# A change to a kernel

A Trainium2 kernel in raw Bass. Each change is traced through the code before it is run; then its result is given, and at the end why.

## The inputs

The reference program's inputs, by name, type and shape:

~~~text
x: float32 [8, 256, 128]
cond_8: float32 [8, 8]
L0_cond_weight: float32 [8, 128, 128]
L0_cond_mask: float32 [128, 128]
L0_cond_bias: float32 [128]
L0_ffn_gate_w: float32 [128, 8]
L0_ffn_Wg: float32 [8, 128, 352]
L0_ffn_Wu: float32 [8, 128, 352]
L0_ffn_Wd: float32 [8, 352, 128]
L0_ffn_Sg: float32 [128, 176]
L0_ffn_Su: float32 [128, 176]
L0_ffn_Sd: float32 [176, 128]
L1_cond_skill_gate: float32 [8, 128, 512]
L1_cond_skill_up: float32 [8, 128, 512]
L1_cond_skill_down: float32 [8, 512, 128]
L1_cond_shared_gate: float32 [128, 512]
L1_cond_shared_up: float32 [128, 512]
L1_cond_shared_down: float32 [512, 128]
L1_ffn_in_proj_w: float32 [384, 128]
L1_ffn_in_proj_b: float32 [384]
L1_ffn_out_proj_w: float32 [128, 128]
L1_ffn_out_proj_b: float32 [128]
L1_ffn_ln1_g: float32 [128]
L1_ffn_ln1_b: float32 [128]
L1_ffn_ln2_g: float32 [128]
L1_ffn_ln2_b: float32 [128]
L1_ffn_wg: float32 [128, 8]
L1_ffn_w1: float32 [8, 128, 512]
L1_ffn_b1: float32 [8, 512]
L1_ffn_w2: float32 [8, 512, 128]
L1_ffn_b2: float32 [8, 128]
~~~

## The kernel

This version passes the check below. Parts that the changes do not touch are left out, as marked.

~~~python
from contextlib import ExitStack
import concourse.bass as bass
from concourse import mybir
import numpy as np
ALU = mybir.AluOpType
ACT = mybir.ActivationFunctionType
AX = mybir.AxisListType
F32 = mybir.dt.float32
F32R = mybir.dt.float32r
F16 = mybir.dt.float16
BF16 = mybir.dt.bfloat16
I32 = mybir.dt.int32
U32 = mybir.dt.uint32
P = 128
B, N, D = 8, 256, 128
T = B * N
NT = T // P
E = 8
F0 = 352
FS = 176
SC = FS // 2
F1 = 512
C1 = F1 // P
C2 = 512 // P
H, HD = 4, 32
G, GN = 16, 16
CAP = T // E
SLOT_TILES = 2 * T // P + E
BIG = 3.0e38
EPS = 1e-5
SKILL_SCALE = 1.0 / 12.0
BLK = 4
NB = NT // BLK
CONST = {}
# ... lines 35 to 40 left out
CONST_W = _at
# ... lines 42 to 45 left out
    def put(name, a):
        c[:, CONST[name][0]:CONST[name][1]] = a
# ... lines 48 to 62 left out
def block_kernel(nc, xT_d, x_d, cond_d, cw_d, cmask_d, cbias_d, vecs_d, const_d, gate_d, wgu_d, wd_d,
                 sgu_d, sd_d, wexp_d, wsh_d, w1_d, w2_d, b1_d, b2_d, wqkv_d, wo_d, bqkv_d, wg_d, cols1_d, out_d):
    with ExitStack() as ctx:
        def sb(name, shape, dt=F32):
            return ctx.enter_context(nc.sbuf_tensor(name, shape, dt))
        def sem(name):
            return ctx.enter_context(nc.semaphore(name))
        bank = [ctx.enter_context(nc.psum_tensor(f"bank{i}", [P, 512], F32)) for i in range(8)]
        row_bank = [bank[i] for i in (2, 3, 6, 7)]
        h0_rows = nc.dram_tensor("h0_rows", [T, D], F32, kind="Internal").ap()
        y_rows = nc.dram_tensor("y_rows", [SLOT_TILES * P, D], F32, kind="Internal").ap()
        x1_rows = nc.dram_tensor("x1_rows", [T, D], F32, kind="Internal").ap()
        xT = sb("xT", [P, T])
        y_bc = sb("y_bc", [P, B * E])
        cw = sb("cw", [P, 2, E, P])
        cmask = sb("cmask", [P, P])
        cbias = sb("cbias", [P, 1])
        vecs = sb("vecs", [P, 7, P])
        cbias_bc, bv_bc, bo_bc, g1_bc, n1_bc, g2_bc, n2_bc = (vecs[:, i, :] for i in range(7))
        const = sb("const", [P, CONST_W])
        gate_w = sb("gate_w", [P, E])
        sgu = sb("sgu", [P, 2 * FS])
# ... lines 85 to 94 left out
        def K(name):
            return const[:, CONST[name][0]:CONST[name][1]]
        wbt = sb("wbt", [P, B, P])
        h0T = sb("h0T", [P, T])
# ... lines 99 to 117 left out
        Q = sb("Q", [P, NT, E])
# ... lines 119 to 134 left out
        sgl = sb("sgl", [SC, 2, 512])
        sul = cw[0:SC, 0].rearrange("p e d -> p (e d)").rearrange("p (a n) -> p a n", a=2)
        sdn = h0r[:, 0:2 * BLK]
        acts = sb("acts", [P, 4, 512])
# ... lines 139 to 177 left out
        def batches(buffer):
            return buffer.rearrange("p (a j d) -> p a j d", a=2, j=BLK)
# ... lines 180 to 192 left out
        shift1 = sb("shift1", [P, 2, BLK])
        y1T = cw[:, :, :, :].rearrange("p a e d -> p (a e) d")
        lg1 = lg
        e1 = lgb
# ... lines 197 to 210 left out
        with ExitStack() as tiles_ctx:
            wgu = tiles_ctx.enter_context(nc.sbuf_tensor("wgu", [P, E * 2 * F0], F32))
            wd = tiles_ctx.enter_context(nc.sbuf_tensor("wd", [P, E, 3, D], F32))
        with ExitStack() as gemma_ctx:
            w_hi, w_lo = ([gemma_ctx.enter_context(nc.sbuf_tensor(f"w_{part}{k}", [P, 2 * F1], F32R)) for k in range(3)]
                          for part in ("hi", "lo"))
            x1T_hi, x1T_lo = (gemma_ctx.enter_context(nc.sbuf_tensor(f"x1T_{part}", [P, 2, N], F32R))
# ... lines 218 to 223 left out
        s_dve = sem("dve_chain")
        s_wb, s_h0p, s_r0p, s_h0, s_h0r, s_h0st, s_lgp = (
            sem(n) for n in ("cond_weights", "h0T_product", "h0_rows_product", "h0T_ready",
                             "h0_rows_ready", "h0_rows_stored", "logits_product"))
# ... lines 228 to 279 left out
        def _(sp):
            sp.dma_start(y_bc[:], cond_d.rearrange("b e -> (b e)").partition_broadcast(P)).then_inc(s_cond, 16)
            sp.dma_start(cw[:, 0], cw_d).then_inc(s_cond, 16)
            sp.dma_start(cmask[:], cmask_d).then_inc(s_cond, 16)
            sp.dma_start(cbias[:], cbias_d).then_inc(s_cond, 16)
            sp.dma_start(vecs[:], vecs_d.partition_broadcast(P)).then_inc(s_cond, 16)
            sp.dma_start(xT[:], xT_d).then_inc(s_xT, 16)
            sp.dma_start(gate_w[:], gate_d).then_inc(s_gate, 16)
            sp.dma_start(const[:], const_d).then_inc(s_const, 16)
            sp.dma_start(sgu[:], sgu_d).then_inc(s_sh, 16)
            sp.dma_start(sd[:], sd_d).then_inc(s_sh, 16)
# ... lines 291 to 293 left out
            for blk in range(NB):
                sp.wait_ge(s_h0r, blk + 1)
                sp.dma_start(h0_rows[512 * blk:512 * blk + 512, :].rearrange("(t p) d -> p t d", p=P),
                             h0r[:, BLK * blk:BLK * blk + BLK, :]).then_inc(s_h0st, 16)
# ... lines 298 to 316 left out
            def store_x1(b, par):
                sp.wait_ge(s_x1, b + 1)
                sp.dma_start(x1_rows[bass.ds(b * N, N), :].rearrange("(t p) d -> p t d", p=P),
                             x1t[:, par]).then_inc(s_x1st, 16)
            def load_gate_up(b, k):
                e = sp.value_load(cix[0:1, k, bass.ds(b, 1)], min_val=0, max_val=E - 1)
                sp.wait_ge(s_wlo[k], b)
                sp.dma_start(wk[k][:, 0:2 * F1], wexp_d[bass.ds(e, 1), :, 0:2 * F1].rearrange("a p n -> (a p) n")).then_inc(s_wk[k], 16)
            def load_down(b, k):
                e = sp.value_load(cix[0:1, k, bass.ds(b, 1)], min_val=0, max_val=E - 1)
                sp.wait_ge(s_dn, b * 6 - 6 + 2 * (k + 1))
                sp.dma_start(wk[k][:, 2 * F1:], wexp_d[bass.ds(e, 1), :, 2 * F1:].rearrange("a p n -> (a p) n")).then_inc(s_wd[k], 16)
            def row_traffic(b, par):
                load_gate_up(b, 0)
                load_gate_up(b, 1)
                load_down(b, 0)
                store_x1(b, par)
                load_down(b, 1)
# ... lines 335 to 358 left out
            nc.gpsimd.tensor_copy(before_b[:], K("before")).then_inc(s_castb, 1)
# ... lines 360 to 365 left out
            def shared_xs(blk):
                pool.wait_ge(s_sde, blk + 1)
                t = xs[:, BLK * blk:BLK * blk + BLK]
                nc.gpsimd.tensor_tensor(t, sdn[:, BLK * (blk % 2):BLK * (blk % 2) + BLK], t, ALU.add).then_inc(s_xs, 1)
# ... lines 370 to 412 left out
            def link(ins):
                chain[0] += 1
                ins.then_inc(s_pool, 1)
                pool.wait_ge(s_pool, chain[0])
            def newton_steps(q):
                w, z, v = rs1[:, q % 2], newton[:, q % 2], var_e[:, q % 2]
                for _ in range(3):
                    link(nc.gpsimd.tensor_tensor(z, w, w, ALU.mult))
                    link(nc.gpsimd.tensor_tensor(z, z, v, ALU.mult))
                    link(nc.gpsimd.tensor_scalar(z, z, -0.5, 1.5, ALU.mult, ALU.add))
                    link(nc.gpsimd.tensor_tensor(w, w, z, ALU.mult))
            def rows(vec):
                return vec.unsqueeze(1).broadcast_to([P, BLK, D])
            def scale_and_shift(q):
                newton_steps(q)
                link(nc.gpsimd.tensor_tensor(shift1[:, q % 2], mv1[:, q % 2, :, 0], rs1[:, q % 2], ALU.mult))
                return nc.gpsimd.tensor_scalar(shift1[:, q % 2], shift1[:, q % 2], -1.0, None, ALU.mult)
# ... lines 430 to 433 left out
                    pool.wait_ge(s_x1g, 16 * B)
                    nc.gpsimd.tensor_tensor(x1g[:], x1g[:], n2_bc.unsqueeze(1).broadcast_to([P, G, D]), ALU.add).then_inc(s_xb, 1)
            for g in range(1, G, 2):
                pool.wait_ge(s_part, E // 2 * (g + 1))
                t = part[:, g % 4 - 1:g % 4 + 1]
                link(nc.gpsimd.tensor_tensor(t[:, :, 0:2], t[:, :, 0:2], t[:, :, 2:4], ALU.add))
                nc.gpsimd.tensor_tensor(t[:, :, 0], t[:, :, 0], t[:, :, 1], ALU.add).then_inc(s_psum, 1)
                if g in (BLK + 1, 2 * BLK + 1, G - 1):
                    q = min(g // BLK - 1, NB - 2)
                    pool.wait_ge(s_seed2, q + 1)
                    scale_and_shift(q).then_inc(s_rs2, 1)
                if g % BLK == 3 and g > BLK:
                    q = g // BLK - 1
                    pool.wait_ge(s_nr2, BLK * (q + 1))
                    link(nc.gpsimd.tensor_tensor(nrg2[:, q % 2], nrm2[:, q % 2], rows(g2_bc), ALU.mult))
                    if q == 0:
                        pool.wait_ge(s_xb, 1)
                    if q >= 2:
                        pool.wait_ge(s_fst[q % 2], 16 * BLK * (q // 2))
                    nc.gpsimd.tensor_tensor(fin[:, q % 2], nrg2[:, q % 2], x1g[:, BLK * q:BLK * q + BLK], ALU.add).then_inc(s_fo, 1)
        @block.scalar
        def _(act):
            act.wait_ge(s_cond, 80)
            for blk in range(NB):
                act.wait_ge(s_h0p, blk + 1)
                nc.scalar.activation(h0T[:, 512 * blk:512 * blk + 512], bank[blk % 2][:], ACT.Identity,
                                     bias=cbias[:]).then_inc(s_h0, 1)
            act.wait_ge(s_cd, 1)
            nc.scalar.activation(ce[:], cd[:], ACT.Exp).then_inc(s_ce, 1)
            def shared_down_copy(blk):
                act.wait_ge(s_sdp, blk + 1)
                if blk >= 2:
                    act.wait_ge(s_xs, blk - 1)
                nc.scalar.activation(sdn[:, BLK * (blk % 2):BLK * (blk % 2) + BLK],
                                     bank[5][:].rearrange("p (t d) -> p t d", t=BLK), ACT.Copy).then_inc(s_sde, 1)
            for n in range(2 * NB):
                act.wait_ge(s_sgp, n + 1)
                if n >= 2:
                    act.wait_ge(s_sact, n - 1)
                nc.scalar.activation(sgl[:, n % 2], bank[n % 2][0:SC, :], ACT.Silu).then_inc(s_ssl, 1)
                nc.scalar.activation(sul[:, n % 2], bank[2 + n % 2][0:SC, :], ACT.Copy).then_inc(s_ssu, 1)
                if n == 3:
                    act.wait_ge(s_h0st, 16 * NB)
                if n % 2 and n > 1:
                    shared_down_copy(n // 2 - 1)
            act.wait_ge(s_dlt, 1)
            nc.scalar.activation(edl[:], dlt[:], ACT.Exp).then_inc(s_edl, 1)
            shared_down_copy(NB - 1)
            nc.scalar.activation(warm[:], cbias[:], ACT.Silu)
            def silu(j, r, ring):
                act.wait_ge(s_G, j + 1)
                if ring:
                    act.wait_ge(s_hm, j - 1)
                nc.scalar.activation(slu[:, r], bank[2 * r][:, 0:F0], ACT.Silu).then_inc(s_sl, 1)
            def hidT_copy(j, r, ring):
                act.wait_ge(s_H, j + 1)
                if ring:
                    act.wait_ge(s_D, j - 1)
                nc.scalar.activation(hidT[:, r], bank[4 + r][:, 0:3 * P], ACT.Copy).then_inc(s_he, 1)
            silu(0, 0, False)
            silu(1, 1, False)
            hidT_copy(0, 0, False)
            silu(2, 0, True)
            hidT_copy(1, 1, False)
            silu(3, 1, True)
            hidT_copy(2, 0, True)
            with act.Fori(1, SLOT_TILES // 4) as jj:
                for u in range(4):
                    silu(jj * 4 + u, u % 2, True)
                    hidT_copy(jj * 4 + (u - 1), (u + 1) % 2, True)
            hidT_copy(SLOT_TILES - 1, 1, True)
            def x1T_copy(b, par):
                act.wait_ge(s_x1p, b + 1)
                nc.scalar.activation(x1T_hi[:, par], bank[6 + par][:, 0:N], ACT.Copy).then_inc(s_x1T, 1)
            def split_hi(b, k, raw, first=False):
                act.wait_ge(s_wk[k] if k < 2 else s_wsh, 16 * b + 16)
                if not first:
                    act.wait_ge(s_gu1, b * 6 - 6 + 2 * (k + 1))
                nc.scalar.activation(w_hi[k][:], raw[:, 0:2 * F1], ACT.Copy).then_inc(s_whi[k], 1)
            def gelu(b, hh, ring):
                act.wait_ge(s_gu1, b * 6 + (hh + 1))
                if ring:
                    act.wait_ge(s_m1, b * 6 + (hh - 1))
                nc.scalar.activation(gl[:, hh % 2], bank[hh % 2][:], ACT.Gelu_apprx_tanh).then_inc(s_gl, 1)
            def z_copy(b):
                act.wait_ge(s_dn, b * 6 + 6)
                nc.scalar.activation(zT[:].rearrange("p (g l n) -> p g l n", g=G, l=B)[:, :, bass.ds(b, 1), :].rearrange("p g a n -> p g (a n)"),
                                     bank[4][:, 0:N].rearrange("p (g n) -> p g n", g=G), ACT.Copy).then_inc(s_z, 1)
            def act_row(b, par, first=False, last=False):
                for hh in range(6):
                    gelu(b, hh, not (first and hh < 2))
                    if hh == 0 and not first:
                        z_copy(b - 1)
                    if hh == 2 and not last:
                        split_hi(b + 1, 0, wk[0])
                    if hh == 4 and not last:
                        x1T_copy(b + 1, 1 - par)
                        split_hi(b + 1, 1, wk[1])
            act.wait_ge(s_D, SLOT_TILES)
            for k, raw in enumerate((*wk, wsh)):
                split_hi(0, k, raw, first=True)
            nc.scalar.activation(warm[:], cbias[:], ACT.Gelu_apprx_tanh)
            act.wait_ge(s_w12p, 1)
            for i in range(2):
                nc.scalar.activation(W12[:, 512 * i:512 * i + 512], bank[2 + i][:], ACT.Copy).then_inc(s_w12, 1)
            x1T_copy(0, 0)
            act.wait_ge(s_c2p, 1)
            nc.scalar.activation(c_ge[:], bank[5][:, 0:P], ACT.Copy).then_inc(s_cge, 1)
            act_row(0, 0, first=True)
            act_row(1, 1)
            with act.Fori(1, B // 2 - 1) as bp:
                for u in range(2):
                    act_row(bp * 2 + u, u)
            act_row(B - 2, 0)
            act_row(B - 1, 1, last=True)
            z_copy(B - 1)
            act.wait_ge(s_attw, 80)
            act.wait_ge(s_bq, 1)
            for blk in range(NB):
                act.wait_ge(s_qkp, blk + 1)
                nc.scalar.activation(qT[:, 512 * blk:512 * blk + 512], bank[2 * (blk % 2)][:], ACT.Identity,
                                     bias=bq_s[:], scale=HD ** -0.5).then_inc(s_qk, 1)
                act.wait_ge(s_kz0, G)
                for h in range(2):
                    a = HD * h
                    nc.scalar.activation(
                        kz[a:a + HD, BLK * blk:BLK * blk + BLK, h, :],
                        bank[2 * (blk % 2) + 1][a:a + HD, :].rearrange("p (g k) -> p g k", g=BLK),
                        ACT.Identity, bias=bqkv[a:a + HD, 1:2]).then_inc(s_ka, 1)
            for i in range(G + 9):
                if i < G:
                    act.wait_ge(s_nm, i + 1)
                    if i >= 2:
                        act.wait_ge(s_PT, i - 1)
                        act.wait_ge(s_rd, i - 1)
                    for h in range(H):
                        nc.scalar.activation(pr[:, i % 2, h], bank[i % 2][:, P * h:P * h + P], ACT.Exp,
                                             bias=nmax[:, i % 2, h:h + 1],
                                             accum_out=den[:, i % 2, h:h + 1]).then_inc(s_pr, 1)
                if i % BLK == 2 and i >= 6 and (i - 6) // BLK < NB:
                    q = (i - 6) // BLK
                    act.wait_ge(s_AT, q + 1)
                    if q >= 2:
                        act.wait_ge(s_Y, q - 1)
                    nc.scalar.activation(attT[:, q % 2], bank[5][:], ACT.Copy).then_inc(s_ae, 1)
                if i % BLK == 1 and i >= 9:
                    q = (i - 9) // BLK
                    if q < NB - 1:
                        act.wait_ge(s_rs1, q + 1)
                    if q >= 2:
                        act.wait_ge(s_YT, q - 1)
                    for j in range(BLK if q < NB - 1 else 0):
                        nc.scalar.activation(nrm[:, q % 2, j], res[:, q % 2, j], ACT.Identity,
                                             bias=shift1[:, q % 2, j:j + 1], scale=rs1[:, q % 2, j:j + 1]).then_inc(s_nr1, 1)
                if i % BLK == 3 and i >= 11:
                    q = (i - 11) // BLK
                    act.wait_ge(s_YT, q + 1)
                    nc.scalar.activation(y1T[:, BLK * q:BLK * q + BLK], bank[7][:].rearrange("p (g k) -> p g k", g=BLK),
                                         ACT.Identity, bias=cols1[:, 1:2], scale=cols1[:, 0:1]).then_inc(s_yT, 1)
            act.wait_ge(s_gap1, 1)
            nc.scalar.activation(e1[:], t8[:], ACT.Exp).then_inc(s_e1, 1)
            act.wait_ge(s_gkp, 1)
            nc.scalar.activation(gkT[:], bank[3][:, 0:P], ACT.Copy).then_inc(s_gkT, 1)
            def normalise2(q):
                act.wait_ge(s_rs2, q + 1)
                if q >= 2:
                    act.wait_ge(s_fo, q - 1)
                for j in range(BLK):
                    nc.scalar.activation(nrm2[:, q % 2, j], macc[:, q % 2, j], ACT.Identity,
                                         bias=shift1[:, q % 2, j:j + 1], scale=rs1[:, q % 2, j:j + 1]).then_inc(s_nr2, 1)
            def base_copy(blk):
                act.wait_ge(s_bp, blk + 1)
                nc.scalar.activation(base[:, BLK * blk:BLK * blk + BLK],
                                     bank[4 + blk][:].rearrange("p (g d) -> p g d", g=BLK), ACT.Copy).then_inc(s_base, 1)
            base_copy(0)
            act.wait_ge(s_gk, 1)
            for g in range(G):
                act.wait_ge(s_ym, g + 1)
                if g >= 4:
                    act.wait_ge(s_acc, g - 3)
                for e in range(E // 2):
                    nc.scalar.activation(part[:, g % 4, e], bank[2 * (g % 4) + 1][:, D * e:D * e + D], ACT.Copy,
                                         scale=gk[:, g, E // 2 + e:E // 2 + e + 1]).then_inc(s_part, 1)
                if g == 0:
                    base_copy(1)
                if g == 1:
                    base_copy(2)
                    base_copy(3)
                if g % BLK == 3 and g > BLK:
                    normalise2(g // BLK - 1)
        @block.tensor
        def _(pe):
            ident = K("ident")
            mm = nc.tensor.matmul
            pe.wait_ge(s_xT, 16)
            def logits(blk):
                pe.wait_ge(s_h0, blk + 1)
                for t in range(BLK * blk, BLK * blk + BLK):
                    last = mm(bank[4][:, E * t:E * t + E], h0T[:, P * t:P * t + P], gate_w[:], start=True, stop=True)
                last.then_inc(s_lgp, 1)
            def keep_warm(count):
                for _ in range(count):
                    mm(bank[5][:], cw[:, 0, 0], cw[:, 0, 0:BLK].rearrange("p e d -> p (e d)"), start=True, stop=True)
            def h0_columns(blk):
                pe.wait_ge(s_wb, blk + 1)
                if blk >= 2:
                    pe.wait_ge(s_h0, blk - 1)
                for b in (2 * blk, 2 * blk + 1):
                    last = mm(bank[blk % 2][:, N * (b % 2):N * (b % 2) + N], wbt[:, b, :], xT[:, N * b:N * b + N],
                              start=True, stop=True)
                last.then_inc(s_h0p, 1)
            def h0_of_tiles(blk):
                for i in range(BLK):
                    t = BLK * blk + i
                    last = mm(row_bank[blk][:, P * i:P * i + P], xT[:, P * t:P * t + P], wbt[:, t // 2, :],
                              start=True, stop=True)
                last.then_inc(s_r0p, 1)
            pe.wait_ge(s_cond, 80)
            keep_warm(3)
            h0_columns(0)
            h0_of_tiles(0)
            keep_warm(1)
            h0_columns(1)
            pe.wait_ge(s_gate, 16)
            logits(0)
            h0_of_tiles(1)
            keep_warm(1)
            h0_columns(2)
            logits(1)
            keep_warm(2)
            h0_columns(3)
            logits(2)
            h0_of_tiles(2)
            logits(3)
            h0_of_tiles(3)
            def prefixes():
                pe.wait_ge(s_castb, 4 + len(rowm))
                pe.wait_ge(s_taken, 1)
                mm(bank[4][:, 128:256], before_b[:], taken[:].rearrange("p t e -> p (t e)"), start=True, stop=True)
                mm(bank[4][:, 256:384], ones_b[:], taken[:].rearrange("p t e -> p (t e)"),
                   start=True, stop=True).then_inc(s_pre, 1)
            def shared_gu(n):
                blk, c = n // 2, n % 2
                if n >= 2:
                    pe.wait_ge(s_ssl, n - 1)
                    pe.wait_ge(s_ssu, n - 1)
                for i in range(2):
                    last = mm(bank[2 * i + c][0:SC, :], sgu[:, FS * i + SC * c:FS * i + SC * c + SC],
                              h0T[:, 512 * blk:512 * blk + 512], start=True, stop=True)
                last.then_inc(s_sgp, 1)
            def shared_down(blk):
                pe.wait_ge(s_sact, 2 * blk + 2)
                if blk >= 1:
                    pe.wait_ge(s_sde, blk)
                for i in range(BLK):
                    for c in range(2):
                        last = mm(bank[5][:, P * i:P * i + P], sact[:, blk % 2, c, P * i:P * i + P],
                                  sd[:, c], start=(c == 0), stop=(c == 1))
                last.then_inc(s_sdp, 1)
            def slot_table():
                pe.wait_ge(s_onehot, 1)
                for i in range(2 * NT):
                    last = mm(bank[4][:, 384:384 + SLOT_TILES], ohlo[:, i, :], ohhi[:, i], start=(i == 0), stop=(i == 2 * NT - 1))
                last.then_inc(s_tab, 1)
            pe.wait_ge(s_sh, 48)
            pe.wait_ge(s_h0r, 2)
            for n in range(2 * NB):
                shared_gu(n)
                if n == 0:
                    prefixes()
                if n == 6:
                    slot_table()
                if n % 2 and n > 1:
                    shared_down(n // 2 - 1)
            shared_down(NB - 1)
            def turn_x(j, r4, ring):
                pe.wait_ge(s_xg[r4], (j // 4 + 1) * 16 if isinstance(j, int) else 16 * 0 + turn_x.count)
                if ring:
                    pe.wait_ge(s_xe, j)
                pe.transpose(bank[6][:, 0:P], xg[:, r4], ident).then_inc(s_X, 1)
            def expert_of(j):
                return pe.value_load(eslot[0:1, j:j + 1] if isinstance(j, int) else eslot[0:1, bass.ds(j, 1)],
                                     min_val=0, max_val=E - 1)
            def gate_up(j, r, ring, e):
                pe.wait_ge(s_xe, j + 1)
                if ring:
                    pe.wait_ge(s_hm, j - 1)
                mm(bank[2 * r][:, 0:F0], xgT[:, r], wgu[:, bass.ds(e * (2 * F0), F0)], start=True, stop=True)
                mm(bank[2 * r + 1][:, 0:F0], xgT[:, r], wgu[:, bass.ds(e * (2 * F0) + F0, F0)],
                   start=True, stop=True).then_inc(s_G, 1)
            def turn_hid(j, r, ring):
                pe.wait_ge(s_hm, j + 1)
                if ring:
                    pe.wait_ge(s_he, j - 1)
                for c in range(3):
                    last = pe.transpose(bank[4 + r][:, P * c:P * c + P], hid[:, r, P * c:P * c + P], ident)
                last.then_inc(s_H, 1)
            def down(j, r, ring, e):
                pe.wait_ge(s_he, j + 1)
                if ring:
                    pe.wait_ge(s_ye, j)
                for c in range(3):
                    last = mm(bank[7][:, 0:P], hidT[:, r, P * c:P * c + P],
                              wd[:, bass.ds(e, 1), c, :].rearrange("p a d -> p (a d)"), start=(c == 0), stop=(c == 2))
                last.then_inc(s_D, 1)
            keep_warm(0)
            pe.wait_ge(s_exp0, 32)
            pe.wait_ge(s_slots, 1)
            turn_x(0, 0, False)
            for j in range(4):
                e = expert_of(j)
                d = expert_of(j - 3) if j >= 3 else None
                if j == 2:
                    pe.wait_ge(s_sde, NB)
                if j >= 2:
                    turn_hid(j - 2, j % 2, False)
                if j >= 3:
                    down(j - 3, (j - 3) % 2, False, d)
                gate_up(j, j % 2, j >= 2, e)
                turn_x(j + 1, (j + 1) % 4, True)
            pe.wait_ge(s_words, 1)
            with pe.Fori(1, SLOT_TILES // 4 - 1) as jj:
                for u in range(4):
                    j = jj * 4 + u
                    turn_x.count = (jj + (2 if u == 3 else 1)) * 16
                    turn_hid(jj * 4 + (u - 2), u % 2, True)
                    if u == 0:
                        word = pe.value_load(words_i[0:1, bass.ds(jj, 1)], min_val=0, max_val=E ** 7 - 1)
                    expert = lambda i: ((word >> (3 * i)) & (E - 1))
                    down(jj * 4 + (u - 3), (u + 1) % 2, True, expert(u))
                    gate_up(j, u % 2, True, expert(u + 3))
                    turn_x(j + 1, (u + 1) % 4, True)
            for j in range(SLOT_TILES - 4, SLOT_TILES + 3):
                e = expert_of(j) if j < SLOT_TILES else None
                d = expert_of(j - 3)
                if j - 2 < SLOT_TILES:
                    turn_hid(j - 2, j % 2, True)
                down(j - 3, (j - 3) % 2, True, d)
                if j < SLOT_TILES:
                    gate_up(j, j % 2, True, e)
                if j + 1 < SLOT_TILES:
                    turn_x(j + 1, (j + 1) % 4, True)
            pe.wait_ge(s_fold, 64)
            for e in range(E):
                for c in range(C2):
                    last = mm(bank[2 + e // 4][:, P * (e % 4):P * (e % 4) + P], w12in[:, 0, e, c],
                              w12in[:, 1, e, c], start=(c == 0), stop=(c == C2 - 1))
            last.then_inc(s_w12p, 1)
            pe.wait_ge(s_b1w2, E * C2)
            for e in range(E):
                last = mm(bank[5][0:E, 0:D], K("eye8")[:, E * e:E * e + E], b1w2[:, e], start=(e == 0), stop=(e == E - 1))
            last.then_inc(s_cp, 1)
            def turn_x1(b, par):
                pe.wait_ge(s_x1, b + 1)
                for i in range(2):
                    last = pe.transpose(bank[6 + par][:, P * i:P * i + P], x1t[:, par, i], ident)
                last.then_inc(s_x1p, 1)
            def weights(k):
                return wk[k] if k < 2 else wsh
            def gemma_gu(b, par, hh, ring):
                k, q = hh // 2, hh % 2
                if q == 0:
                    pe.wait_ge(s_wlo[k], b + 1 if k < 2 else 1)
                if hh == 0:
                    pe.wait_ge(s_x1lo, b + 1)
                if ring:
                    pe.wait_ge(s_m1, b * 6 + (hh - 1))
                for i in range(2):
                    for c in range(2):
                        a = F1 * i + P * (2 * q + c)
                        o = bank[2 * i + hh % 2][:, N * c:N * c + N]
                        mm(o, w_hi[k][:, a:a + P], x1T_hi[:, par], start=True, stop=False)
                        mm(o, w_hi[k][:, a:a + P], x1T_lo[:, par], start=False, stop=False)
                        last = mm(o, w_lo[k][:, a:a + P], x1T_hi[:, par], start=False, stop=True)
                last.then_inc(s_gu1, 1)
            def gemma_down(b, hh, first):
                k, q = hh // 2, hh % 2
                pe.wait_ge(s_m1, b * 6 + (hh + 1))
                if q == 0 and k < 2:
                    pe.wait_ge(s_wd[k], (b + 1) * 16)
                if hh == 0 and not first:
                    pe.wait_ge(s_z, b)
                w = weights(k)
                for c in range(2):
                    a = 2 * F1 + P * (2 * q + c)
                    last = mm(bank[4][:, 0:N], w[:, a:a + P], hb[:, hh % 2, N * c:N * c + N],
                              start=(hh == 0 and c == 0), stop=(hh == 5 and c == 1), skip_group_check=True)
                last.then_inc(s_dn, 1)
            def pe_row(b, par, first=False, last=False):
                for hh in range(6):
                    gemma_gu(b, par, hh, not (first and hh < 2))
                    if hh > 0:
                        gemma_down(b, hh - 1, first)
                    elif not first:
                        gemma_down(b - 1, 5, False)
                    if hh == 4 and not last:
                        turn_x1(b + 1, 1 - par)
            pe.wait_ge(s_wsh, 16)
            turn_x1(0, 0)
            pe.wait_ge(s_c8, 1)
            mm(bank[5][:, 0:D], K("repeat8")[0:E], c_e[:], start=True, stop=True).then_inc(s_c2p, 1)
            pe.wait_ge(s_w12, 2)
            pe_row(0, 0, first=True)
            pe_row(1, 1)
            with pe.Fori(1, B // 2 - 1) as bp:
                for u in range(2):
                    pe_row(bp * 2 + u, u)
            pe_row(B - 2, 0)
            pe_row(B - 1, 1, last=True)
            gemma_down(B - 1, 5, False)
            pe.wait_ge(s_attw, 80)
            pe.wait_ge(s_z, B)
            for blk in range(NB):
                if blk >= 2:
                    pe.wait_ge(s_qk, blk - 1)
                    pe.wait_ge(s_kk, 2 * (blk - 1))
                    pe.wait_ge(s_ka, 2 * (blk - 1))
                    pe.wait_ge(s_vv, blk - 1)
                for i in range(2):
                    last = mm(bank[2 * (blk % 2) + i][:], wqkv[:, D * i:D * i + D], zT[:, 512 * blk:512 * blk + 512],
                              start=True, stop=True)
                last.then_inc(s_qkp, 1)
                for j in range(BLK):
                    last = mm(bank[4 + blk % 2][:, P * j:P * j + P], group(zT, BLK * blk + j), wqkv[:, 2 * D:3 * D],
                              start=True, stop=True)
                last.then_inc(s_V, 1)
            pe.wait_ge(s_qk, NB)
            pe.wait_ge(s_kk, 2 * NB)
            pe.wait_ge(s_ka, 2 * NB)
            pe.wait_ge(s_vv, NB)
            for i in range(G + 9):
                g = i
                if g < G:
                    if g >= 2:
                        pe.wait_ge(s_pr, H * (g - 1))
                    mm(bank[g % 2][:], group(qT, g), kz[:, g].rearrange("p h k -> p (h k)"), start=True, stop=False)
                    mm(bank[g % 2][:], ident_b[:], mask_b[:].rearrange("p h k -> p (h k)"),
                       start=False, stop=True).then_inc(s_S, 1)
                g = i - 1
                if 0 <= g < G:
                    pe.wait_ge(s_pr, H * (g + 1))
                    if g >= 2:
                        pe.wait_ge(s_pe, g - 1)
                    for h in range(H):
                        last = pe.transpose(bank[2 + g % 2][:, P * h:P * h + P], pr[:, g % 2, h], ident)
                    last.then_inc(s_PT, 1)
                g = i - 2
                if 0 <= g < G:
                    pe.wait_ge(s_pe, g + 1)
                    if g >= 1:
                        pe.wait_ge(s_att, g)
                    for h in range(H):
                        last = mm(bank[4][:, HD * h:HD * h + HD], prT[:, g % 2, P * h:P * h + P], vv[:, g, HD * h:HD * h + HD],
                                  start=True, stop=True)
                    last.then_inc(s_O, 1)
                if i % BLK == 2 and i >= 6 and (i - 6) // BLK < NB:
                    q = (i - 6) // BLK
                    pe.wait_ge(s_att, BLK * (q + 1))
                    if q >= 1:
                        pe.wait_ge(s_ae, q)
                    for j in range(BLK):
                        last = pe.transpose(bank[5][:, P * j:P * j + P], att[:, q % 2, j], ident)
                    last.then_inc(s_AT, 1)
                if i % BLK == 3 and i >= 7 and (i - 7) // BLK < NB:
                    q = (i - 7) // BLK
                    if q >= 1:
                        pe.wait_ge(s_res, q)
                    for j in range(BLK):
                        mm(bank[6][:, P * j:P * j + P], group(zT, BLK * q + j), ident, start=(j == 0), stop=False,
                           skip_group_check=True)
                    pe.wait_ge(s_ae, q + 1)
                    for j in range(BLK):
                        last = mm(bank[6][:, P * j:P * j + P], attT[:, q % 2, P * j:P * j + P], wo[:], start=False,
                                  stop=True, skip_group_check=True)
                    last.then_inc(s_Y, 1)
                if i % BLK == 3 and i >= 11:
                    q = (i - 11) // BLK
                    if q < NB - 1:
                        pe.wait_ge(s_nr1, BLK * (q + 1))
                    else:
                        pe.wait_ge(s_nr1v, 1)
                    if q >= 1:
                        pe.wait_ge(s_lgc, q)
                    for j in range(BLK):
                        last = pe.transpose(bank[7][:, P * j:P * j + P], nrm[:, q % 2, j], ident)
                    last.then_inc(s_YT, 1)
                if i % BLK == 0 and i >= 12:
                    q = (i - 12) // BLK
                    pe.wait_ge(s_yT, q + 1)
                    for g in range(BLK * q, BLK * q + BLK):
                        last = mm(bank[7][:, E * (g % BLK):E * (g % BLK) + E], y1T[:, g], wg[:], start=True, stop=True)
                    last.then_inc(s_l1, 1)
            def moe_product(g):
                for i in range(2):
                    last = mm(bank[2 * (g % 4) + i][:], y1T[:, g], W12[:, 512 * i:512 * i + 512], start=True, stop=True)
                last.then_inc(s_ym, 1)
            moe_product(0)
            for g in range(G):
                if g == G - BLK:
                    pe.wait_ge(s_lgc, NB)
                mm(bank[4 + g // BLK][:, P * (g % BLK):P * (g % BLK) + P], y1T[:, g], ident, start=(g % BLK == 0), stop=False,
                   skip_group_check=True)
            pe.wait_ge(s_oh1, 1)
            flat = lambda t: t[:].rearrange("p g e -> p (g e)")
            mm(bank[2][:, 0:P], rowm["row_before"][:], flat(tsum_b), start=True, stop=False)
            mm(bank[2][:, 0:P], rowm["row_same"][:], flat(exb), start=False, stop=False)
# ... lines 940 to 959 left out
        def _(dve):
            v = nc.vector
            chain = [0]
            def link(ins):
                chain[0] += 1
                ins.then_inc(s_dve, 1)
                dve.wait_ge(s_dve, chain[0])
            def row(ap, n):
                return ap.unsqueeze(1).broadcast_to([P, n, ap.shape[-1]])
            def col(ap, n=E):
                return ap.unsqueeze(2).broadcast_to([P, ap.shape[-1], n])
            def first_max(vals, n, top, index, onehot, tmp):
                link(v.tensor_reduce(top, vals, AX.X, ALU.max))
                link(v.tensor_tensor(tmp, vals, col(top), ALU.is_lt))
                link(v.scalar_tensor_tensor(out=tmp, in0=tmp, scalar=float(E), in1=row(K("iota")[:, 0:E], n),
                                            op0=ALU.mult, op1=ALU.add))
                link(v.tensor_reduce(index, tmp, AX.X, ALU.min))
                link(v.tensor_tensor(onehot, row(K("iota")[:, 0:E], n), col(index), ALU.is_equal))
            def moments(src, q):
                for j in range(BLK):
                    ins = v.bn_stats(st1[:, q % 2, j], src[:, q % 2, j])
                link(ins)
                for j in range(BLK):
                    ins = v.bn_aggr(mv1[:, q % 2, j], st1[:, q % 2, j])
                link(ins)
                w, u = rs1[:, q % 2], var_e[:, q % 2]
                link(v.tensor_scalar(u, mv1[:, q % 2, :, 1], EPS, None, ALU.add))
                link(v.tensor_scalar(w.bitcast(I32), u.bitcast(I32), 1, None, ALU.logical_shift_right))
                return v.tensor_scalar(w.bitcast(I32), w.bitcast(I32), -1.0, float(0x5f3759df), ALU.mult, ALU.add)
            def last_normalise(src, out, q):
                w, z, h = rs1[:, q % 2], newton[:, q % 2], half_var[:, q % 2]
                link(v.tensor_scalar(h, var_e[:, q % 2], -0.5, None, ALU.mult))
                for _ in range(3):
                    link(v.tensor_tensor(z, w, w, ALU.mult))
                    link(v.tensor_tensor(z, z, h, ALU.mult))
                    link(v.scalar_tensor_tensor(out=w, in0=z, scalar=1.5, in1=w, op0=ALU.add, op1=ALU.mult))
                for j in range(BLK):
                    ins = v.tensor_scalar(out[:, q % 2, j], src[:, q % 2, j], mv1[:, q % 2, j, 0:1],
                                          rs1[:, q % 2, j:j + 1], ALU.subtract, ALU.mult)
                return ins
            dve.wait_ge(s_cond, 80)
            def masked(half):
                a, z = E // 2 * half, E // 2 * (half + 1)
                chain[0] += 1
                v.tensor_tensor(cw[:, 1, a:z], cw[:, 0, a:z], row(cmask[:], E // 2), ALU.mult).then_inc(s_dve, 1)
            masked(0)
            dve.wait_ge(s_dve, chain[0])
            for blk in range(NB):
                for e in range(E):
                    if blk == 0 and e == 2:
                        masked(1)
                    for b in (2 * blk, 2 * blk + 1):
                        y = y_bc[:, E * b + e:E * b + e + 1]
                        if e == 0:
                            ins = v.tensor_scalar(wbt[:, b], cw[:, 1, e], y, None, ALU.mult)
                        else:
                            dve.wait_ge(s_dve, chain[0] - 1)
                            ins = v.scalar_tensor_tensor(out=wbt[:, b], in0=cw[:, 1, e], scalar=y, in1=wbt[:, b],
                                                         op0=ALU.mult, op1=ALU.add)
                        chain[0] += 1
# ... lines 1020 to 1025 left out
            def h0_rows_out(blk):
                dve.wait_ge(s_r0p, blk + 1)
                v.tensor_tensor(h0r[:, BLK * blk:BLK * blk + BLK], row_bank[blk][:].rearrange("p (t d) -> p t d", t=BLK),
                                row(cbias_bc, BLK), ALU.add).then_inc(s_h0r, 1)
            h0_rows_out(0)
            h0_rows_out(1)
# ... lines 1032 to 1076 left out
            def token_weights():
                dve.wait_ge(s_edl, 1)
                link(v.tensor_scalar(sdl[:], edl[:], 1.0, None, ALU.add))
                link(v.reciprocal(pk[:, 0], sdl[:]))
                link(v.tensor_tensor(pk[:, 1], edl[:], pk[:, 0], ALU.mult))
            def row_softmax():
                dve.wait_ge(s_ce, 1)
                link(v.tensor_reduce(cs[:, 1], ce[:], AX.X, ALU.add))
                link(v.reciprocal(cs[:, 2], cs[:, 1]))
                link(v.tensor_tensor(rw[:], ce[:], col(cs[:, 2]), ALU.mult))
            def row_first_expert():
                first_max(rw[:], B, cs[:, 3], cs[:, 4], coh[:], c8[:])
                link(v.tensor_copy(cix[:, 0], cs[:, 4]))
                link(v.scalar_tensor_tensor(out=rwb[:], in0=coh[:], scalar=-BIG, in1=rw[:], op0=ALU.mult, op1=ALU.add))
            def row_second_expert():
                first_max(rwb[:], B, cs[:, 5], cs[:, 4], coh[:], c8[:])
                link(v.tensor_copy(cix[:, 1], cs[:, 4]))
                dve.sem_inc(s_cr, 1)
            def row_weights():
                link(v.tensor_tensor(cs[:, 6], cs[:, 3], cs[:, 5], ALU.add))
                link(v.reciprocal(cs[:, 7], cs[:, 6]))
                for k, m in enumerate((3, 5)):
                    link(v.tensor_tensor(cs[:, m], cs[:, m], cs[:, 7], ALU.mult))
                    link(v.tensor_scalar(cs[:, 6], cs[:, m], SKILL_SCALE, None, ALU.mult))
                    link(v.scalar_tensor_tensor(out=cwt[:, k], in0=cs[:, m], scalar=1.0 - SKILL_SCALE, in1=cs[:, 6],
                                                op0=ALU.mult, op1=ALU.add))
            def xgT_copy(j, r, ring):
                dve.wait_ge(s_X, j + 1)
                if ring:
                    dve.wait_ge(s_G, j - 1)
                v.tensor_copy(xgT[:, r], bank[6][:, 0:P]).then_inc(s_xe, 1)
            def hidden(j, r, ring):
                dve.wait_ge(s_sl, j + 1)
                if ring:
                    dve.wait_ge(s_H, j - 1)
                v.tensor_tensor(hid[:, r, 0:F0], slu[:, r], bank[2 * r + 1][:, 0:F0], ALU.mult).then_inc(s_hm, 1)
            def y_copy(j, r4, stored):
                dve.wait_ge(s_D, j + 1)
                if stored is not None:
                    dve.wait_ge(s_yst[r4], stored)
                v.tensor_copy(ysb[:, r4], bank[7][:, 0:P]).then_inc(s_ye, 1)
# ... lines 1118 to 1126 left out
            def b1_by_w2(e, c):
                b1_col = b1[:, bass.ds(e, 1), c]
                out = b1w2[:, bass.ds(e, 1), :].rearrange("p a d -> p (a d)")
                w2_rows = w12in[:, 1, bass.ds(e, 1), c, :].rearrange("p a d -> p (a d)")
                if c == 0:
                    ins = v.tensor_scalar(out, w2_rows, b1_col, None, ALU.mult)
                else:
                    dve.wait_ge(s_b1w2, e * C2 + c)
                    ins = v.scalar_tensor_tensor(out=out, in0=w2_rows, scalar=b1_col, in1=out, op0=ALU.mult, op1=ALU.add)
                ins.then_inc(s_b1w2, 1)
# ... lines 1137 to 1179 left out
            def x1_lo(b, par):
                dve.wait_ge(s_x1T, b + 1)
                v.tensor_tensor(x1T_lo[:, par], bank[6 + par][:, 0:N], x1T_hi[:, par].bitcast(F32),
                                ALU.subtract).then_inc(s_x1lo, 1)
            def split_lo(b, k, raw):
                dve.wait_ge(s_whi[k], b + 1)
                v.tensor_tensor(w_lo[k][:], raw[:, 0:2 * F1], w_hi[k][:].bitcast(F32), ALU.subtract).then_inc(s_wlo[k], 1)
            def row_args(b, gathered, old):
                if isinstance(b, int):
                    return dict(gathered=gathered, old=old, p=lambda k, t: pk[:, k, t:t + 1], xs=lambda t: xs[:, t])
                return dict(gathered=gathered, old=old, p=lambda k, t: pk[:, k, bass.ds(t, 1)],
                            xs=lambda t: xs[:, bass.ds(t, 1), :].rearrange("p a d -> p (a d)"))
            def gemma_hid(b, hh, ring):
                k = hh // 2
                dve.wait_ge(s_gl, b * 6 + (hh + 1))
                if ring:
                    dve.wait_ge(s_dn, b * 6 + (hh - 1))
                if k < 2:
                    w = cwt[:, k, b:b + 1] if isinstance(b, int) else cwt[:, k, bass.ds(b, 1)]
                    ins = v.scalar_tensor_tensor(out=hb[:, hh % 2], in0=gl[:, hh % 2], scalar=w,
                                                 in1=bank[2 + hh % 2][:], op0=ALU.mult, op1=ALU.mult)
                else:
                    ins = v.tensor_tensor(hb[:, hh % 2], gl[:, hh % 2], bank[2 + hh % 2][:], ALU.mult)
                ins.then_inc(s_m1, 1)
            def dve_row(b, par, gathered, old, first=False, last=False):
                for hh in range(6):
                    gemma_hid(b, hh, not (first and hh < 2))
                    if hh == 2 and not last:
                        x1_row(b + 1, 1 - par, row_args(b, gathered, old))
                    if hh == 3 and not last:
                        split_lo(b + 1, 0, wk[0])
                    if hh == 4 and not last:
                        x1_lo(b + 1, 1 - par)
                    if hh == 5 and not last:
                        split_lo(b + 1, 1, wk[1])
# ... lines 1215 to 1347 left out
def kernel(**a):
# ... lines 1349 to 1352 left out
    def chunked(w, p=P):
        w = w.reshape(*w.shape[:-2], w.shape[-2] // p, p, w.shape[-1])
        return np.moveaxis(w, -2, 0)
# ... lines 1356 to 1358 left out
    def gemma(gate, up, down):
        d = np.moveaxis(down.reshape(-1, C1, P, D), 2, 1).reshape(-1, P, C1 * D)
        return np.concatenate([gate.reshape(-1, D, F1), up.reshape(-1, D, F1), d], axis=2)
    c = {k[3:]: v for k, v in a.items() if k.startswith("L1_")}
    ins = {
        "xT": x.T,
        "x_rows": x,
        "cond": a["cond_8"],
        "cw": a["L0_cond_weight"].transpose(2, 0, 1),
        "cmask": a["L0_cond_mask"].T,
        "cbias": a["L0_cond_bias"].reshape(D, 1),
# ... lines 1370 to 1391 left out
    for name, v in ins.items():
        v = np.ascontiguousarray(v)
        arrays[f"in_{name}"] = v
        args.append(nc.dram_tensor(f"in_{name}", v.shape, mybir.dt.from_np(v.dtype), kind="ExternalInput").ap())
    args.append(nc.dram_tensor("out", [B, N, D], F32, kind="ExternalOutput").ap())
# ... lines 1397 to 1400 left out
~~~

## The check

Each version is built for the chip and then run in the instruction-level simulator with its race detector on. The run must end, and the outputs must be finite and agree with the reference within bounds. A version can fail by a data race, a semaphore race, a deadlock, NaN or inf, wrong values, a read of memory that it has not written, or a refusal by the build. The simulator fills memory that was never written with NaN and refuses most reads of bytes that still belong to an earlier tile.

## Change 1, to the kernel above

~~~diff
--- before.py
+++ after.py
@@ -736,7 +736,7 @@
                     last = mm(bank[7][:, 0:P], hidT[:, r, P * c:P * c + P],
                               wd[:, bass.ds(e, 1), c, :].rearrange("p a d -> p (a d)"), start=(c == 0), stop=(c == 2))
                 last.then_inc(s_D, 1)
-            keep_warm(0)
+            keep_warm(1)
             pe.wait_ge(s_exp0, 32)
             pe.wait_ge(s_slots, 1)
             turn_x(0, 0, False)
~~~

### Trace

1. One hunk. `keep_warm(0)` becomes `keep_warm(1)` on TensorE, between `shared_down(NB - 1)` and `pe.wait_ge(s_exp0, 32)`. This adds one `mm(bank[5][:], cw[:, 0, 0], cw[:, 0, 0:BLK]...)` with `start=True, stop=True`. It writes all 512 columns of `bank[5]`, reads `cw[:, 0, 0:4]`, waits on nothing and increments nothing.

2. Legality. The stationary operand is [128, 128] fp32 in SBUF, the moving operand is [128, 4·128 = 512], and the output is [128, 512] fp32, one bank. This is within the one-bank limit. No space is added and no semaphore count changes.

3. Neighbours on TensorE. NB = 16 / 4 = 4. The loop over n = 0..7 calls `shared_down(0)` at n = 3, `shared_down(1)` at n = 5 and `shared_down(2)` at n = 7. `shared_down(3)` follows the loop. It waits `s_sact >= 8` and `s_sde >= 3`, writes `bank[5][:, P*i:P*i+P]` for i = 0..3, and its last matmul raises `s_sdp` to 4. The definitions of `turn_x` through `down` emit nothing, so the new matmul is the next TensorE instruction. The Trainium skill, page "PSUM — Partial Sum Buffer", states that matmuls start and complete in program order, so the new write lands after the products of block 3.

4. Who reads block 3's result in `bank[5]`? ScalarE, in `shared_down_copy(NB - 1)`: `act.wait_ge(s_sdp, blk + 1)` waits for 4, `act.wait_ge(s_xs, blk - 1)` waits for 2, then `activation(sdn[...], bank[5][:]..., ACT.Copy).then_inc(s_sde, 1)` raises `s_sde` to 4. Before it ScalarE also waits `s_dlt >= 1` and runs an Exp.

5. Is the new write ordered after that read? It would need `s_sde >= 4`. The waits on `s_sde` that TensorE has passed are 1, 2 and 3, from `pe.wait_ge(s_sde, blk)` for blk = 1, 2, 3. The value 3 covers the copies of blocks 0, 1 and 2. The wait for 4 is `pe.wait_ge(s_sde, NB)` at `j == 2` in the later loop, ahead of `turn_hid`; it comes after the new matmul. No earlier wait can imply it either: the copy depends on `s_sdp` = 4, which comes from the instruction directly before the new matmul, and no wait stands between those two.

6. Is the read ordered after the new write instead? ScalarE waits only for `s_sdp >= 4`, raised by the previous matmul. The new matmul increments nothing. The last TensorE semaphore ScalarE has seen otherwise is `s_sgp >= 8`, which is earlier. So a TensorE write of `bank[5][:]` and a ScalarE read of `bank[5][:]` touch the same bytes on all 128 partitions with no order in either direction. The same skill page states that two engines on one bank and quadrant collide, and that the hardware neither arbitrates nor stalls. This is a data race, and the missing order is independent of timing.

7. The effect on values. With `start=True` the matmul overwrites the whole bank. If it lands before the copy, `sdn[:, 4:8]` receives the warm-up product in place of the shared expert's output for tiles 12..15, and `shared_xs(3)` adds it into `xs`. The result would be wrong, but the unordered pair is met earlier.

8. The operands in `cw`. `sul` is a view of `cw[0:SC, 0]` as [88, 2, 512], so `sul[:, 0]` is `cw[0:88, 0, 0:4]`, which the new matmul reads. ScalarE last writes `sul[:, 0]` at n = 6 and `sul[:, 1]` at n = 7. TensorE waited `s_ssu >= 6` at n = 7, which covers writes n = 0..5 only. `shared_down(3)` waits `s_sact >= 8`; the producer of `s_sact` is in the left-out lines, so whether it carries the n = 6 write is not shown. The bytes themselves were loaded by `sp.dma_start(cw[:, 0], cw_d)` and awaited with `s_cond >= 80`, so no unwritten memory is read.

9. Later users of `bank[5]`. `turn_hid` with r = 1 writes it first at j = 3, after the `s_sde >= 4` wait and after the new matmul in program order. The later overwrite of `cw` as `y1T` waits on `s_YT`, far downstream on TensorE. Both are ordered.

10. Deadlock and semaphore races: the change adds no wait and no increment, so every count is met as before.

11. Forecast. The build should accept the instruction. In the run, the added matmul's write to `bank[5]` is unordered with ScalarE's read in `shared_down_copy(3)` on every schedule, because `pe.wait_ge(s_sde, NB)` comes too late. The race detector should report this first; wrong values rank behind it.

Verdict before the run: it fails with a data race (chance of passing: 3 in 100).

### Result

The version failed with a data race.

~~~text
PsumBankConflict: PSUM bank conflict (core 0): Activation READ(bank5) and the earlier PE WRITE(bank5) both use PSUM bank 5, partitions 0-31, and nothing orders them: the earlier instruction is PE instruction #130 and engine Activation is only synchronized with PE instructions through #129.
Prior Instruction I-1847 :  PE Matmult out=[dt.float32@bank5_set:[[512, 128], [1, 512]]] in=[dt.float32@cw_set:[[2048, 128], [1, 512]], dt.float32@cw_set:[[2048, 128], [1, 128]]] start_tensor_calc=True stop_tensor_calc=True tile_size=(128, 128) tile_position=(0, 0) 
Current Instruction I-1070 : ACT Activation wait:S[xs_ready]>=2 out=[dt.float32@h0r_set+512:[[2048, 128], [1, 512]]] in=[dt.float32@bank5_set:[[512, 128], [1, 512]], 0, 1, 0] func=ActivationFunctionType.Copy  update:S[shared_down_copied]++1
~~~

## Trying a fix

Steps 5 and 6 found this fault. PE #130 is the added `keep_warm(1)` matmul; #129 is the last product of `shared_down(3)`, which raises `s_sdp` to 4. The ScalarE read, with `xs_ready` >= 2, is `shared_down_copy(3)`. TensorE must wait for `s_sde` = 4 before the warm-up.

~~~diff
--- before.py
+++ after.py
@@ -737,4 +737,5 @@
                               wd[:, bass.ds(e, 1), c, :].rearrange("p a d -> p (a d)"), start=(c == 0), stop=(c == 2))
                 last.then_inc(s_D, 1)
+            pe.wait_ge(s_sde, NB)
             keep_warm(1)
             pe.wait_ge(s_exp0, 32)
~~~

`s_sde` reaches 4 only when the last copy has read `bank[5]`, so the warm-up write follows it. ScalarE's earlier `sul` writes precede that copy, which also orders the `cw` reads. The count is reachable without new increments. The main risk is deadlock: left-out DVE or GpSimd lines for `s_dlt` or `s_xs` might need `turn_x(0)` or the first products. Their likely place is earlier, so a pass is expected. Chance of passing: 90 in 100.

The patched version passed the check.

The run confirms that `pe.wait_ge(s_sde, NB)` cures the fault and that the feared deadlock over `s_dlt` or `s_xs`, a guess at left-out lines, does not occur; the patched version was not run on a chip. The wait for 4 is needed where the warm-up now stands; a warm-up before block 3's products, once `s_sde` is 3, would also follow every earlier copy. The patch gives up overlap of the last copy with `turn_x(0)` to `turn_x(2)` and the first two `gate_up` calls.

## Why change 1 failed

The rule comes from the Trainium skill, "PSUM — Partial Sum Buffer": two engines on one bank and quadrant need a semaphore order. In the passing kernel `keep_warm(0)` emitted nothing, the other `keep_warm` writes to `bank[5]` precede `shared_down(0)` in matmul order, and `pe.wait_ge(s_sde, NB)` at `j == 2` comes ahead of the next write there.

On a chip, not run, the version with change 1 would be harmed: overlapping accesses raise `PSUM_COLLISION` by that page, and a matmul that lands first replaces block 3's shared-expert result before the copy.

The trace in hindsight. Steps 5 and 6 decided it, and they hold.

Step 8 looked to left-out lines, the producer of `s_sact`, and left open whether the read of `cw` races ScalarE's write of `sul[:, 0]` at n = 6. Printed lines close the question already in the version with change 1: ScalarE issues its `sul` writes at n = 6 and n = 7 before `shared_down_copy(2)`, which raises `s_sde` to 3, and `shared_down(3)` waits for that 3 before the warm-up. Step 8 missed this wait, which step 5 names. The wrong values of step 7 were not reached.

To carry over. When a dummy warm-up matmul is enabled at a new point, find the last real result in its target PSUM bank and check that the new write is ordered after that result's reader, by a wait on TensorE whose count covers that reader or by one that implies it. A helper that is safe at its early call sites can overwrite a live bank at a later one.
